# A change to a kernel

A Trainium2 kernel in raw Bass. Each change is traced through the code before it is run; then its result is given, and at the end why.

## The inputs

From the reference program:

~~~python
kernel_name = 'mk_adaln_d1_jaxref_r8_8dd2cb'
~~~

The reference program's inputs, by name, type and shape:

~~~text
L0_attn_feature: float32 [32, 256, 128]
L0_attn_wq_w: float32 [128, 128]
L0_attn_wq_b: float32 [128]
L0_attn_w2_w: float32 [128]
L0_attn_w2_b: float32 [1]
L0_attn_ln_g: float32 [128]
L0_attn_ln_b: float32 [128]
L0_ffn_router_w: float32 [128, 8]
L0_ffn_router_b: float32 [8]
L0_ffn_W1: float32 [8, 128, 512]
L0_ffn_b1: float32 [8, 512]
L0_ffn_W2: float32 [8, 512, 128]
L0_ffn_b2: float32 [8, 128]
L0_c: float32 [32, 128]
L0_wmod: float32 [128, 768]
~~~

## The kernel

This version passes the check below. Parts that the changes do not touch are left out, as marked.

~~~python
from contextlib import ExitStack
import concourse.bass as bass
from concourse import mybir
F32 = mybir.dt.float32
I32 = mybir.dt.int32
U32 = mybir.dt.uint32
ALU = mybir.AluOpType
ACT = mybir.ActivationFunctionType
AX = mybir.AxisListType
B, T, D = 32, 256, 128
W = 64
TB = 16
NBLK = T // TB
NSLOT = W // TB
G, GB = 4, B // 4
E, F = 8, 512
FC = F // 128
TOK = B * TB
NTOK = B * T
NROWT = NBLK * G
NSCAN = NBLK - NSLOT
LN_EPS = 1e-5
NFIRST = B // 4
MASKED = -1e37
TAKEN = -3e38
Q32 = 32
BY_QUADRANT = [g * GB + b8 for b8 in range(GB) for g in range(G)]
BY_QUADRANT_KEYS = [(g * GB + b8, k) for b8 in range(GB) for k in range(2) for g in range(G)]
CHUNKS = ((0, 6, 56), (6, 4, 42), (10, 3, 32), (13, 3, 32))
TILE0 = [sum(c[2] for c in CHUNKS[:n]) for n in range(len(CHUNKS))]
NTILES = sum(c[2] for c in CHUNKS)
MAXB = max(c[1] for c in CHUNKS)
MAXR = G * MAXB
MAXT = max(c[2] for c in CHUNKS)
RING = 8
LEAD = 5
WRING = 4
for _blk0, _nb, _nt in CHUNKS:
    assert _nt >= 2 * G * _nb + E - 1
SEGMENTS = ((0, 3, None, 0, None), (3, 7, 0, 14, None), (7, 10, 1, 14, 0), (10, 12, 2, 16, 1))
TAIL = ((3, 32, (10, 11, 12)),)
TICKS = 21
STEP0 = 2
NEXT_Q = STEP0 + 8
STREAMS = {}
def _streams():
# ... lines 47 to 49 left out
    for key, c, k, times in plan:
        STREAMS[key] = (c, k, times, tile, tuple(uses), tuple(w_uses))
# ... lines 52 to 59 left out
    for key, c, k, times in plan:
        WORD0[key] = word
        PACK.setdefault(c, (word, packed(k), k * times // packed(k)))
        word += k * times // packed(k)
    return word
def ring_uses(k, q, ring=RING):
    return (k - q + ring - 1) // ring
OUT, HIDDEN, RELU, OUTPUT, DONE = 1, 2, 3, 4, 5
def packed(k):
    return min(k // 2, 8)
CHUNK_USES = {}
WORD0, PACK = {}, {}
NWORDS = _streams()
def adaln_block_kernel(nc, feature, wq_w, wq_b, w2_w, w2_b, ln_g, ln_b, router_w, router_b,
                       W1, b1, W2, b2, c, wmod, out):
    h2_dram = nc.dram_tensor("h2_dram", [NTOK, D], F32, kind="Internal").ap()
    y_dram = nc.dram_tensor("y_dram", [1 + 2 * NTOK + 128 * NTILES + RING, D], F32, kind="Internal").ap()
    with ExitStack() as ctx:
        def sb(name, shape, dtype=F32):
            return ctx.enter_context(nc.sbuf_tensor(name, shape, dtype))
        def sem(name):
            return ctx.enter_context(nc.semaphore(name))
        ps_h = ctx.enter_context(nc.psum_tensor("ps_h", [128, 2, 512], F32))
        ps_y = ctx.enter_context(nc.psum_tensor("ps_y", [128, 512], F32))
        ps_x = ctx.enter_context(nc.psum_tensor("ps_x", [128, 512], F32))
        ps_wide = ctx.enter_context(nc.psum_tensor("ps_wide", [128, 1024], F32))
        ps_scan = ctx.enter_context(nc.psum_tensor("ps_scan", [128, 512], F32))
        ps_epi = ctx.enter_context(nc.psum_tensor("ps_epi", [128, 512], F32))
# ... lines 88 to 90 left out
        w2_sb = sb("w2_sb", [128, E, FC, D])
# ... lines 92 to 146 left out
        ones = sb("ones", [128, 128])
# ... lines 148 to 172 left out
        experts = sb("experts", [128, NWORDS], U32)
# ... lines 174 to 178 left out
        hid = sb("hid", [128, 2, FC, 128])
        y_out = sb("y_out", [128, RING, D])
# ... lines 181 to 184 left out
        b2_sb = sb("b2_sb", [128, E, D])
# ... lines 186 to 219 left out
        s_router = sem("s_router")
# ... lines 221 to 287 left out
        s_rank = sem("s_rank")
        s_hi = sem("s_hi")
        s_oh = sem("s_oh")
        s_tab = sem("s_tab")
        s_tabs = sem("s_tabs")
        s_xg = [sem(f"s_xg{q}") for q in range(RING)]
        s_xTp = sem("s_xTp")
        s_xT = sem("s_xT")
        s_w1c = [sem(f"s_w1c{q}") for q in range(WRING)]
        s_b2z = sem("s_b2z")
        s_h1 = sem("s_h1")
        s_hid = sem("s_hid")
        s_y = sem("s_y")
        s_yo = sem("s_yo")
        s_give = [sem(f"s_give{q}") for q in range(RING)]
        s_yc = [sem(f"s_yc{b}") for b in range(2)]
        s_cmb = sem("s_cmb")
        s_res = sem("s_res")
        s_out = [sem(f"s_out{b}") for b in range(2)]
        block = ctx.enter_context(nc.Block())
        def wait_apart(eng, semaphore, value):
            value = value if isinstance(value, int) else eng.snap(value)
            eng.wait_ge(s_const, 1)
            eng.wait_ge(semaphore, value)
        def load_rows(eng, n):
            eng.dma_start(rows_in[n % 4], feature[4 * n:4 * (n + 1)].rearrange("b (h p) d -> p (b h) d", p=128)
                          ).then_inc(s_x2[n % 4], 16)
        def norm_banks(n):
            return (ps_x, ps_y) if n % 2 == 0 else (ps_scan, ps_epi)
        @block.sync
        def _(sp):
# ... lines 319 to 324 left out
            sp.dma_start(wqb_col[:, :], wq_b.rearrange("(d a) -> d a", a=1)).then_inc(s_attn_w, 16)
            sp.dma_start(w2_col[:, :], w2_w.rearrange("(d a) -> d a", a=1)).then_inc(s_attn_w, 16)
            sp.dma_start(w2b_col[:, :], w2_b.rearrange("(d a) -> d a", a=1).to_broadcast([128, 1])
                         ).then_inc(s_attn_w, 16)
            sp.dma_start(lng_bc, ln_g.rearrange("(a d) -> a d", a=1).to_broadcast([128, D])).then_inc(s_attn_w, 16)
            sp.dma_start(lnb_bc, ln_b.rearrange("(a d) -> a d", a=1).to_broadcast([128, D])).then_inc(s_attn_w, 16)
            sp.dma_start(rw_sb[:, :], router_w).then_inc(s_router, 16)
            sp.dma_start(rb_sb[:, :], router_b.rearrange("(a e) -> a e", a=1).to_broadcast([128, E])
                         ).then_inc(s_router, 16)
            sp.wait_ge(s_b2z, 1)
            sp.dma_start(b2_sb[0:1, :, :], b2.rearrange("(a e) d -> a e d", a=1)).then_inc(s_router, 16)
            for b in range(B):
                g, b8 = b // GB, b % GB
                sp.dma_start(x_sb[TB * b8:TB * (b8 + 1), :, g, :],
                             feature[b].rearrange("(k t) d -> t k d", t=TB)).then_inc(s_x, 16)
            for n in range(4, NFIRST):
                sp.wait_ge(s_xt1, n - 3)
                load_rows(sp, n)
            for e in range(E):
                sp.dma_start(w2_sb[:, e, :, :], W2[e].rearrange("(c p) d -> p c d", p=128)).then_inc(s_w2, 16)
            def store_values(s):
                slot = s % NSLOT
                sp.wait_ge(s_v, 2 * s + 2)
                for g in range(G):
                    row = Q32 * g + TB * (slot % 2)
                    sp.dma_start(ring_rows[row:row + TB, slot // 2, :, :],
                                 v_rows[Q32 * g:Q32 * g + TB, :, :]).then_inc(s_ring, 16)
            def store_h2(blk):
                sp.wait_ge(s_h2r, blk + 1)
                sp.dma_start(h2_dram[TOK * blk:TOK * (blk + 1), :].rearrange("(g p) d -> p g d", p=128),
                             h2_row[:, :, :]).then_inc(s_h2st, 16)
            def load_results(blk):
                b = blk % 2
                for n, (blk0, _, _) in enumerate(CHUNKS):
                    if blk == blk0:
                        for q in range(RING):
                            sp.wait_ge(s_give[q], 16 * CHUNK_USES[n][q] + 16)
                if blk >= 2:
                    sp.wait_ge(s_out[b], 16 * G * (blk // 2))
                else:
                    sp.wait_ge(s_shift, 1)
                for k in range(2):
                    rows = 1 + k * NTOK + TOK * blk
                    sp.dma_start(yc[:, b, k, :, :],
                                 y_dram[rows:rows + TOK, :].rearrange("(g p) d -> p g d", p=128)
                                 ).then_inc(s_yc[b], 16)
            def store_result(blk):
                sp.wait_ge(s_res, blk + 1)
                for g in range(G):
                    sp.dma_start(out[GB * g:GB * (g + 1), TB * blk:TB * (blk + 1), :],
                                 yc[:, blk % 2, 0, g, :]).then_inc(s_out[blk % 2], 16)
            def rows_stored(blocks):
                sp.wait_ge(s_ring, 16 * G * blocks + ROWS0)
                sp.sem_inc(s_rows, 1)
            w_taken_by = [None] * WRING
            w_word = [None]
            def load_weights(key, n):
                chunk, k, _, tile0, _, _ = STREAMS[key]
                m = packed(k)
                if n % m == 0:
                    at = WORD0[key] + n // m
                    w_word[0] = sp.value_load(experts[0:1, at:at + 1], min_val=0, max_val=8 ** m - 1)
                q = n % k % WRING
                if w_taken_by[q] is not None:
                    sp.wait_ge(s_h1, w_taken_by[q] + 1 + SEED2)
                w_taken_by[q] = tile0 + n
                e = w_word[0] // 8 ** (n % m) % 8
                sp.dma_start(w1_cur[:, q, :], W1[bass.ds(e, 1), :, :].rearrange("a d f -> d (a f)")
                             ).then_inc(s_w1c[q], 16)
            def begin_weights(key):
                sp.wait_ge(s_tabs, STREAMS[key][0] + 1)
                for n in range(WLEAD):
                    load_weights(key, n)
# ... lines 398 to 400 left out
            for n_seg, (s0, s1, chunk, k, comb) in enumerate(SEGMENTS):
# ... lines 402 to 404 left out
                for s in range(s0, s1):
                    first = None if comb is None else CHUNKS[comb][0] + 2 * (s - s0)
                    if first is not None:
                        load_results(first)
                        load_results(first + 1)
                    for t in range(TICKS):
                        n = (s - s0) * k + t + WLEAD
                        if key and t < k and n < (s1 - s0) * k:
                            load_weights(key, n)
                        if first is not None and t == 10:
                            store_result(first)
                        if t == 15:
                            store_h2(s + NSLOT - 1)
                    if first is not None:
                        store_result(first + 1)
                    store_values(s)
                    rows_stored(s + 1)
            store_h2(NBLK - 1)
            for n_tail in range(len(TAIL)):
                key = ("tail", n_tail)
                begin_weights(key)
                for n in range(WLEAD, STREAMS[key][1]):
                    load_weights(key, n)
            rest = range(TAIL[0][2][0], NBLK)
            for blk in rest[:2]:
                load_results(blk)
            for blk in rest:
                store_result(blk)
                if blk + 2 in rest:
                    load_results(blk + 2)
            sp.wait_ge(s_ring, 16 * G * NSCAN + ROWS0)
            sp.wait_ge(s_h2st, 16 * NBLK + SEED)
            for b in range(2):
                sp.wait_ge(s_out[b], 16 * G * (NBLK // 2))
            for q in range(RING):
                sp.wait_ge(s_give[q], 16 * CHUNK_USES[len(CHUNKS) - 1][q] + 16)
        @block.gpsimd
        def _(pool):
            n = [0]
            def order(ins):
                ins.then_inc(s_pool, 1)
                n[0] += 1
                pool.wait_ge(s_pool, n[0])
            order(pool.memset(ident[:, :], 0.0))
            order(pool.affine_select(out=ident[:, :], in_=ident[:, :], compare_op=ALU.not_equal, fill=1.0,
                                     base=0, pattern=[[-1, 128]], channel_multiplier=1))
            pool.sem_inc(s_ident, 1)
            pool.memset(b2_sb[:, :, :], 0.0).then_inc(s_b2z, 1)
            order(pool.memset(mask[:, :, :], 0.0))
            order(pool.memset(below[:, :], 1.0))
            order(pool.memset(diag[:, :], 0.0))
            order(pool.memset(unit[:, :], 0.0))
            order(pool.memset(q_blk[:, :, :], 0.0))
            order(pool.memset(r_pad[:, 0:TB, :], 0.0))
            order(pool.memset(r_pad[:, TB, :], 1.0))
            order(pool.memset(coef_bd[:, :, :, :], 0.0))
            order(pool.memset(own_g[:, :], 0.0))
# ... lines 462 to 511 left out
            for q in range(RING):
                row = 1 + 2 * NTOK + 128 * NTILES + q
                pool.dma_start(y_dram[row:row + 1, :], y_out[0:1, q, :]).then_inc(s_give[q], 16)
            def rstd_of(n_th):
                pool.wait_ge(s_mvv, n_th * G)
                pool.tensor_tensor(rstd[:, :], mv[:, :, 1], eps_t[:, 0:G], ALU.add).then_inc(s_var, 1)
                pool.tensor_tensor(nmean[:, :], mv[:, :, 0], minus1[:, :], ALU.mult).then_inc(s_var, 1)
                pool.wait_ge(s_var, 3 * n_th - 1)
                pool.tensor_tensor(rstd[:, :], rstd[:, :], mhalf[:, 0:G], ALU.pow).then_inc(s_var, 1)
                pool.wait_ge(s_var, 3 * n_th)
                pool.tensor_tensor(nmr[:, :], nmean[:, :], rstd[:, :], ALU.mult).then_inc(s_rs, 1)
            taken_by = [None] * RING
            def gather(key, n):
                chunk, k, _, tile0, _, _ = STREAMS[key]
                blk0, nb, _ = CHUNKS[chunk]
                q = n % k % RING
                if taken_by[q] is not None:
                    pool.wait_ge(s_xTp, taken_by[q] + 1)
                taken_by[q] = tile0 + n
                pool.indirect_dma_start(xg[:, q, :], None, h2_dram[0:TOK * (blk0 + nb), :],
                                        bass.IndirectOffsetOnAxis(take_row[:, tile0 + n:tile0 + n + 1], 0)
                                        ).then_inc(s_xg[q], 16)
            def scatter(key, n):
                _, k, _, tile0, _, _ = STREAMS[key]
                q = n % k % RING
                pool.wait_ge(s_yo, tile0 + n + 1 + SEED2)
                pool.indirect_dma_start(y_dram, bass.IndirectOffsetOnAxis(give_row[:, tile0 + n:tile0 + n + 1], 0),
                                        y_out[:, q, :], None).then_inc(s_give[q], 16)
            def begin(key):
                pool.wait_ge(s_tabs, STREAMS[key][0] + 1)
                blk0, nb, _ = CHUNKS[STREAMS[key][0]]
                pool.wait_ge(s_h2st, 16 * (blk0 + nb) + SEED)
                for n in range(LEAD):
                    gather(key, n)
            def body(blk, key, it):
                k, times = STREAMS[key][1:3] if key else (0, 0)
                for t in range(TICKS if blk is not None else k + DONE + 1):
                    if blk is not None and t == 1:
                        rstd_of(2 * blk + 1)
                    if blk is not None and t == EPI_NORM - 1:
                        rstd_of(2 * blk + 2)
                    if t < k and it * k + t + LEAD < k * times:
                        gather(key, it * k + t + LEAD)
                    if 0 <= t - DONE < k:
                        scatter(key, it * k + t - DONE)
# ... lines 557 to 569 left out
        def _(act):
# ... lines 571 to 588 left out
            def tanh_values(blk, slot, done):
                wait_apart(act, s_yT, blk + SEED)
                wait_apart(act, s_vT, done)
                act.activation(gate_T[:, :].rearrange("p (b t) -> p b t", t=TB),
                               ring_T[:, :, bass.ds(slot * TB, TB)], ACT.Tanh).then_inc(s_tanh, 1)
            def scale_attn(blk, groups):
                if 0 in groups:
                    act.wait_ge(s_rs, 2 * blk + 1)
                for g in groups:
                    act.activation(z_sb[:, g, :], ps_epi[:, D * g:D * (g + 1)], ACT.Identity,
                                   scale=rstd[:, g:g + 1], bias=nmr[:, g:g + 1]).then_inc(s_z, 1)
            def normalise(blk, g):
                if g == 0:
                    wait_apart(act, s_rs, 2 * blk + 2)
                act.activation(z_sb[:, g, :], x_sb[:, blk, g, :], ACT.Identity,
                               scale=rstd[:, g:g + 1], bias=nmr[:, g:g + 1]).then_inc(s_xn, 1)
            def h2_cols(blk):
                act.wait_ge(s_h2ps, blk + 1)
                act.activation(h2_T[:, :], ps_epi[:, :], ACT.Copy).then_inc(s_h2, 1)
            def top_exp(blk):
                act.wait_ge(s_rt, blk * N_RT + RT_DTOP)
                act.activation(etop, dtop, ACT.Exp).then_inc(s_etop, 1)
            def queries_out(s):
                act.wait_ge(s_q_ps, s + 1)
                act.activation(q_blk[:, :, 0:TB], ps_scan[:, :].rearrange("p (b t) -> p b t", t=TB), ACT.Identity,
                               scale=w2_col[:, 0:1], bias=wqb_w2[:, 0:1]).then_inc(s_q, 1)
            def window_exp(s):
                act.wait_ge(s_cen, s + 1)
                act.activation(prob[:, :, :], score[:, :, :], ACT.Exp).then_inc(s_p, 1)
            def zero_exp(s):
                act.activation(z_zero, m_old, ACT.Exp, scale=-1.0, bias=w2b_col[:, 0:1]).then_inc(s_ez, 1)
            def old_rows(s):
                act.wait_ge(s_o_ps, s + 1 + SEED)
                act.activation(o_rows[:, :, :], ps_wide[:, :].rearrange("p (b d) -> p b d", d=D),
                               ACT.Copy).then_inc(s_o, 1)
            def values_out(s, half):
                act.wait_ge(s_v_ps, 2 * s + 1 + half)
                if half == 0:
                    act.wait_ge(s_ring, 16 * G * s + ROWS0)
                act.activation(v_rows[:, 4 * half:4 * half + 4, :],
                               ps_wide[:, 512 * half:512 * (half + 1)].rearrange("p (b d) -> p b d", d=D),
                               ACT.Copy).then_inc(s_v, 1)
            def step_exp(s, j):
                act.wait_ge(s_max, s * TB + j + 1)
                act.activation(wgt[:, j, 0:j + 1], cross[:, 0:j + 1, j], ACT.Exp,
                               bias=neg_max[:, j:j + 1]).then_inc(s_e, 1)
            def tile_cols(n, i):
                act.wait_ge(s_xTp, n + i + 1)
                act.wait_ge(s_h1, n + i + 1)
                act.activation(x_T[:, i % 2, :], ps_x[:, 0:128], ACT.Copy).then_inc(s_xT, 1)
            def relu(n, i, e):
                act.wait_ge(s_h1, n + i + 1 + SEED2)
                act.wait_ge(s_y, n + i + 1)
                for f in range(FC):
                    m = act.activation(hid[:, i % 2, f, :], ps_h[:, i % 2, 128 * f:128 * (f + 1)], ACT.Relu,
                                       bias=b1_sb[:, e, f:f + 1])
                m.then_inc(s_hid, 1)
            def tile_out(n, i, used):
                act.wait_ge(s_y, n + i + 1 + SEED2)
                act.wait_ge(s_give[i % RING], 16 * used + 16)
                act.activation(y_out[:, i % RING, :], ps_y[:, 0:128], ACT.Copy).then_inc(s_yo, 1)
            def body(s, blk, done, scan, key, it, n):
                k = STREAMS[key][1] if key else 0
                m = packed(k)
                words = [act.value_load(experts[0:1, bass.ds(it * (k // m) + WORD0[key] + w, 1)], min_val=0,
                                        max_val=8 ** m - 1) for w in range(k // m)] if k else []
                for t in range(TICKS if blk is not None else k + DONE + 1):
                    if scan:
                        if STEP0 <= t < STEP0 + TB:
                            step_exp(s, t - STEP0)
                    i = t - DONE
                    if 0 <= i < k:
                        tile_out(n, i, STREAMS[key][4][i % RING] + it * ring_uses(k, i % RING) + i // RING)
                    if scan:
                        if t == STEP0 + 2:
                            old_rows(s)
                        if t == NEXT_Q:
                            queries_out(s + 1)
                    if blk is not None:
                        if t == STEP0 + TB:
                            top_exp(blk)
                            if done is not None:
                                tanh_values(blk + 1, (blk + 1) % NSLOT, done)
                        if t in (STEP0, STEP0 + 1):
                            scale_attn(blk, range(2 * (t - STEP0), 2 * (t - STEP0) + 2))
                        if EPI_NORM <= t < EPI_NORM + G:
                            normalise(blk, t - EPI_NORM)
                        if t == EPI_LOGITS:
                            h2_cols(blk)
                    if scan and t == STEP0 + TB:
                        window_exp(s + 1)
                        zero_exp(s + 1)
                        for half in range(2):
                            values_out(s, half)
                    if 0 <= t - OUT < k:
                        tile_cols(n, t - OUT)
                    i = t - RELU
                    if 0 <= i < k:
                        relu(n, i, words[i // m] // 8 ** (i % m) % 8)
# ... lines 688 to 701 left out
            for n in range(len(TAIL)):
                key = ("tail", n)
                act.wait_ge(s_tabs, STREAMS[key][0] + 1)
                body(None, None, None, False, key, 0, STREAMS[key][3])
        @block.tensor
        def _(pe):
# ... lines 708 to 723 left out
            def transpose_groups(dst, src, sem_done):
                for g in range(G):
                    m = pe.transpose(dst[:, 128 * g:128 * (g + 1)], src[:, 128 * g:128 * (g + 1)], ident[:, :])
                m.then_inc(sem_done, 1)
# ... lines 728 to 737 left out
            for half in range(2):
                if half:
                    pe.wait_ge(s_ring, 1)
                else:
                    pe.wait_ge(s_vT, SEED2)
                    pe.wait_ge(s_pro, PRO_GATES)
                for b in range(B):
# ... lines 745 to 748 left out
            def y_to_rows(blk):
                pe.wait_ge(s_yT, blk + 1 + SEED)
                transpose_groups(ps_epi, y_T, s_ytok)
            def h2_to_cols(blk):
                pe.wait_ge(s_h2r, blk + 1)
                for g in range(G):
                    m = pe.transpose(ps_epi[:, 128 * g:128 * (g + 1)], h2_row[:, g, :], ident[:, :])
                m.then_inc(s_h2ps, 1)
            def logits(blk):
                pe.wait_ge(s_h2, blk + 1)
                for g in range(G):
                    m = pe.matmul(ps_epi[:, E * g:E * (g + 1)], h2_T[:, 128 * g:128 * (g + 1)], rw_sb[:, :],
                                  start=True, stop=True)
                m.then_inc(s_lg, 1)
            def queries(s):
                pe.wait_ge(s_r, s * N_R + SEED)
                pe.matmul(ps_scan[:, :], wq_sb[:, :], h_T[:, (s + NSLOT) % NBLK, :], start=True,
                          stop=True).then_inc(s_q_ps, 1)
            def scores(s):
                pe.wait_ge(s_q, s + 1)
                wait_apart(pe, s_vT, 2 * s + SEED2)
                for b in BY_QUADRANT:
                    g, b8 = b // GB, b % GB
                    m = pe.matmul(ps_scan[Q32 * g:Q32 * (g + 1), W * b8:W * (b8 + 1)], q_blk[:, b, :],
                                  ring_T[:, b, :], start=True, stop=True)
                m.then_inc(s_s_ps, 1)
            def cross_scores(s):
                wait_apart(pe, s_pT, s + 1)
                for b, k in BY_QUADRANT_KEYS:
                        g, b8 = b // GB, b % GB
                        quad = slice(Q32 * g, Q32 * (g + 1))
                        m = pe.matmul(ps_scan[quad, TB * b8:TB * (b8 + 1)], s_T[quad, b8, k, :],
                                      prob_T[quad, b8, k, 0:TB], start=(k == 0), stop=(k == 1))
                m.then_inc(s_r_ps, 1)
            def weigh_old(s):
                wait_apart(pe, s_rows, s + 1)
                for b, k in BY_QUADRANT_KEYS:
                        g, b8 = b // GB, b % GB
                        quad = slice(Q32 * g, Q32 * (g + 1))
                        m = pe.matmul(ps_wide[quad, D * b8:D * (b8 + 1)], prob_T[quad, b8, k, :],
                                      ring_rows[quad, k, b8, :], start=(k == 0), stop=(k == 1))
                m.then_inc(s_o_ps, 1)
            def values_cols(s):
                for half in range(2):
                    wait_apart(pe, s_coef, 2 * s + 1 + half)
                    if half == 0:
                        pe.wait_ge(s_o, s + 1)
                    for b8 in range(4 * half, 4 * half + 4):
                        at = 512 * half + G * TB * (b8 % 4)
                        m = pe.matmul(ps_wide[:, at:at + G * TB], o_rows[:, b8, :],
                                      coef_bd[:, b8, :, 0:TB], start=True, stop=True)
                    m.then_inc(s_vT_ps, 1)
            def values_rows(s, half):
                for b8 in range(4 * half, 4 * half + 4):
                    m = pe.matmul(ps_wide[:, D * b8:D * (b8 + 1)], coef_bd[:, b8, :, :], o_rows[:, b8, :],
                                  start=True, stop=True)
                m.then_inc(s_v_ps, 1)
            def route(n):
# ... lines 807 to 810 left out
                pe.matmul(ps_epi[:, 256:256 + E * nr], ones[:, :], pick[:, 0:nr, :], start=True,
                          stop=True).then_inc(s_rank, 1)
                for m in range(2 * t0, 2 * (t0 + nr)):
                    q, c, r = m // 4, m // 2 % 2, m % 2
# ... lines 815 to 817 left out
                pe.wait_ge(s_tabs, n + 1)
            def tile_transpose(n, i, used):
                pe.wait_ge(s_xg[i % RING], 16 * used + 16)
                pe.wait_ge(s_xT, n + i + 1)
                pe.transpose(ps_x[:, 0:128], xg[:, i % RING, :], ident[:, :]).then_inc(s_xTp, 1)
            def tile_hidden(n, i, used):
                pe.wait_ge(s_xT, n + i + 1 + SEED)
                pe.wait_ge(s_w1c[i % WRING], 16 * used + 16)
                pe.wait_ge(s_hid, n + i + 1)
                for f in range(FC):
                    m = pe.matmul(ps_h[:, i % 2, 128 * f:128 * (f + 1)], w1_cur[:, i % WRING, 128 * f:128 * (f + 1)],
                                  x_T[:, i % 2, :], start=True, stop=True)
                m.then_inc(s_h1, 1)
            def tile_output(n, i, e):
                pe.wait_ge(s_hid, n + i + 1 + SEED2)
                pe.wait_ge(s_yo, n + i + SEED2)
                for f in range(FC):
                    pe.matmul(ps_y[:, 0:128], hid[:, i % 2, f, :], w2_sb[:, e, f, :], start=(f == 0), stop=False)
                pe.matmul(ps_y[:, 0:128], ones[:, :], b2_sb[:, e, :], start=False, stop=True).then_inc(s_y, 1)
            pe.wait_ge(s_attn_w, 16 * 6)
            pe.wait_ge(s_router, 16 * 3)
            pe.wait_ge(s_w2, 16 * E)
            def body(s, blk, scan, key, it, n):
                k = STREAMS[key][1] if key else 0
                m = packed(k)
                words = [pe.value_load(experts[0:1, bass.ds(it * (k // m) + WORD0[key] + w, 1)], min_val=0,
                                       max_val=8 ** m - 1) for w in range(k // m)] if k else []
                for t in range(TICKS if blk is not None else k + DONE + 1):
                    if scan:
                        if t == 1:
                            cross_scores(s)
                            weigh_old(s)
                        if t == NEXT_Q:
                            queries(s + 1)
                        if t == STEP0 + TB:
                            values_cols(s)
                            scores(s + 1)
                            for half in range(2):
                                values_rows(s, half)
                    if blk is not None:
                        if t == 0:
                            if scan:
                                pe.wait_ge(s_cen, s + 1)
                            y_to_rows(blk)
                        if t == EPI_COLS:
                            h2_to_cols(blk)
                        if t == EPI_LOGITS:
                            logits(blk)
                    i = t - HIDDEN
                    if 0 <= i < k:
                        tile_hidden(n, i, STREAMS[key][5][i % WRING] + it * ring_uses(k, i % WRING, WRING)
                                    + i // WRING)
                    i = t - OUTPUT
                    if 0 <= i < k:
                        tile_output(n, i, words[i // m] // 8 ** (i % m) % 8)
                    if t < k:
                        tile_transpose(n, t, STREAMS[key][4][t % RING] + it * ring_uses(k, t % RING) + t // RING)
# ... lines 875 to 891 left out
        def _(dve):
            n = [0]
            def order(ins):
                ins.then_inc(s_pro, 1)
                n[0] += 1
                dve.wait_ge(s_pro, n[0])
# ... lines 898 to 923 left out
            def first_stats(k):
                dve.wait_ge(s_x2[k % 4], 16 * (k // 4 + 1))
                for i in range(8):
                    m = dve.bn_stats(st_all[:, 8 * k + i, :], rows_in[k % 4][:, i, :])
                m.then_inc(s_st1, 1)
                dve.wait_ge(s_st1, k + 1)
                for i in range(8):
                    m = dve.bn_aggr(mv_all[:, 8 * k + i, :], st_all[:, 8 * k + i, :])
                m.then_inc(s_mv1, 1)
            def first_scale(k):
                dve.wait_ge(s_rstd1, 2 * k + 2)
                for i in range(8):
                    n_th = 8 * k + i
                    m = dve.tensor_scalar(rows_in[k % 4][:, i, :], rows_in[k % 4][:, i, :], mv_all[:, n_th, 0:1],
                                          rstd_all[:, n_th:n_th + 1], ALU.subtract, ALU.mult)
                m.then_inc(s_xn1, 1)
            first_stats(0)
            first_stats(1)
            def clip(dst, src):
                order(dve.tensor_copy(ga_sb, src))
                order(dve.scalar_tensor_tensor(ga_abs, ga_sb, -1.0, ga_sb, ALU.mult, ALU.max))
                order(dve.tensor_scalar(ga_abs, ga_abs, 0.25, None, ALU.max))
                order(dve.tensor_scalar(ga_sgn, ga_sb, 0.0, 2.0, ALU.is_ge, ALU.mult))
                order(dve.scalar_tensor_tensor(dst, ga_sgn, -1.0, ga_abs, ALU.add, ALU.mult))
# ... lines 948 to 975 left out
            def gate_h(blk):
                dve.wait_ge(s_tanh, blk + 1)
                dve.scalar_tensor_tensor(y_T[:, :], gate_T[:, :], 1.0, h_T[:, blk, :], ALU.add,
                                         ALU.mult).then_inc(s_yT, 1)
            def norm_stats(src, n_th):
                for g in range(G):
                    m = dve.bn_stats(stats[:, g, :], src(g))
                m.then_inc(s_st, 1)
                dve.wait_ge(s_st, n_th)
                dve.tensor_copy(idle[:, :], stats[:, G - 1, 0:1])
                for g in range(G):
                    dve.bn_aggr(mv[:, g, :], stats[:, g, :]).then_inc(s_mvv, 1)
            def stats_attn(blk):
                dve.wait_ge(s_ytok, blk + 1)
                norm_stats(lambda g: ps_epi[:, D * g:D * (g + 1)], blk + 1)
            def epilogue(p, blk):
                if p % 2:
                    return
                g = (p - P_SCALE) % 8 // 2
                if P_SCALE <= p < P_SCALE + 8:
                    dve.wait_ge(s_z, G * blk + g + 1)
                    dve.tensor_tensor(z_sb[:, g, :], z_sb[:, g, :], g_scale[:, g, :], ALU.mult).then_inc(s_zg, 1)
                g = p % 8 // 2
                if P_RES <= p < P_RES + 8:
                    dve.wait_ge(s_zg, G * blk + g + 1)
                    dve.tensor_tensor(x_sb[:, blk, g, :], z_sb[:, g, :], x_sb[:, blk, g, :], ALU.add).then_inc(s_x1, 1)
                if P_STATS <= p < P_STATS + 8:
                    wait_apart(dve, s_x1, G * blk + g + 1)
                    dve.bn_stats(stats[:, g, :], x_sb[:, blk, g, :]).then_inc(s_st2, 1)
                if P_AGGR <= p < P_AGGR + 8:
                    if g == 0:
                        dve.wait_ge(s_st2, G * blk + G)
                        dve.tensor_copy(idle[:, :], stats[:, G - 1, 0:1])
                    dve.bn_aggr(mv[:, g, :], stats[:, g, :]).then_inc(s_mvv, 1)
                g = (p - P_MOD) % 8 // 2
                if P_MOD <= p < P_MOD + 8:
                    dve.wait_ge(s_xn, G * blk + g + 1)
                    dve.tensor_tensor(z_sb[:, g, :], z_sb[:, g, :], cb_row[:, g, :], ALU.mult).then_inc(s_h2a, 1)
                if P_SHIFT <= p < P_SHIFT + 8:
                    if g == 0:
                        dve.wait_ge(s_h2st, 16 * blk + SEED)
                    dve.wait_ge(s_h2a, G * blk + g + 1)
                    m = dve.tensor_tensor(h2_row[:, g, :], z_sb[:, g, :], sb_row[:, g, :], ALU.add)
                    if g == G - 1:
                        m.then_inc(s_h2r, 1)
            def over_e(v):
                return v.unsqueeze(2).to_broadcast([128, G, E])
            def over_g(v):
                return v.unsqueeze(1).to_broadcast([128, G, E])
            def route_a(blk):
                k = [0]
                def step(ins):
                    ins.then_inc(s_rt, 1)
                    k[0] += 1
                    dve.wait_ge(s_rt, blk * N_RT + k[0])
# ... lines 1031 to 1046 left out
            def route_b(blk):
                k = [RT_DTOP]
                def step(ins, last=False):
                    ins.then_inc(s_rt, 1)
                    k[0] += 1
                    if not last:
                        dve.wait_ge(s_rt, blk * N_RT + k[0])
# ... lines 1054 to 1060 left out
            def route(n):
# ... lines 1062 to 1066 left out
                def step(ins):
                    ins.then_inc(s_route, 1)
                    n_route[0] += 1
                    dve.wait_ge(s_route, n_route[0])
# ... lines 1071 to 1117 left out
                in_words = exp_f[:, 0:nt].rearrange("p (w i) -> p w i", i=m)
                step(dve.tensor_tensor(in_words, in_words, pow8[:, 0:m].unsqueeze(1).to_broadcast([128, words, m]),
                                       ALU.mult))
                step(dve.tensor_reduce(word_f[:, 0:words], in_words, AX.X, ALU.add))
                step(dve.tensor_copy(experts[:, word0:word0 + words], word_f[:, 0:words]))
                dve.wait_ge(s_tab, 2 * (t0 + nr))
                number, less, second, empty, away = (tab[:, k, 0:nt] for k in range(5))
                step(dve.tensor_copy(number, ps_epi[:, 0:nt]))
                step(dve.tensor_scalar(less, number, -1.0, 0.0, ALU.add, ALU.max))
                step(dve.tensor_scalar(second, number, float(NTOK), -float(NTOK), ALU.is_gt, ALU.mult))
                step(dve.tensor_tensor(take_row[:, tiles], less, second, ALU.add))
                step(dve.tensor_scalar(empty, number, 0.0, 128.0 * TILE0[n], ALU.is_equal, ALU.mult))
                step(dve.tensor_tensor(less, number, empty, ALU.add))
                step(dve.tensor_scalar(second, number, 0.0, None, ALU.is_equal))
                step(dve.tensor_tensor(away, second, spare[:, 0:nt], ALU.mult))
                dve.tensor_tensor(give_row[:, tiles], away, less, ALU.add).then_inc(s_tabs, 1)
                dve.wait_ge(s_tabs, n + 1)
            def combine(i, blk, b, half):
                g = i % G
                y1, y2 = yc[:, b, 0, g, :], yc[:, b, 1, g, :]
                if i == 0:
                    dve.wait_ge(s_yc[b], 32 * half + 32)
                if i >= G:
                    dve.wait_ge(s_cmb, 15 * blk + i - G + 1)
                if i < G:
                    dve.tensor_scalar(y1, y1, g1_all[:, bass.ds(blk * G + g, 1)], None, ALU.mult).then_inc(s_cmb, 1)
                elif i < 2 * G:
                    dve.scalar_tensor_tensor(y1, y2, g2_all[:, bass.ds(blk * G + g, 1)], y1, ALU.mult,
                                             ALU.add).then_inc(s_cmb, 1)
                elif i < 3 * G:
                    dve.tensor_tensor(y1, y1, g_ffn[:, g, :], ALU.mult).then_inc(s_cmb, 1)
                else:
                    m = dve.tensor_tensor(y1, y1, x_sb[:, blk, g, :], ALU.add)
                    m.then_inc(s_cmb if i < 4 * G - 1 else s_res, 1)
            def window_max(s):
                dve.wait_ge(s_s_ps, s + 1)
# ... lines 1154 to 1166 left out
            def window_sum(s):
                dve.wait_ge(s_p, s + SEED + 1)
                dve.wait_ge(s_o_ps, s + SEED)
                dve.transpose(prob_T[:, :, :, :].rearrange("p b k i -> p (b k) i"),
                              prob[:, :, :].rearrange("p b (k c) -> p (b k) c", c=Q32)).then_inc(s_pT, 1)
                dve.tensor_scalar(m_rel, m_old, w2b_col[:, 0:1], None, ALU.subtract).then_inc(s_sm, 1)
                dve.wait_ge(s_sm, s * N_SM + 4)
                dve.tensor_tensor(tmp_d[:, :, :], diag[:, :].unsqueeze(2).to_broadcast([128, TB, GB]),
                                  m_rel.unsqueeze(1).to_broadcast([128, TB, GB]), ALU.mult).then_inc(s_sm, 1)
                dve.tensor_reduce(z_part, prob[:, :, :], AX.X, ALU.add).then_inc(s_sm, 1)
                dve.wait_ge(s_sm, s * N_SM + 6)
                dve.wait_ge(s_ez, s + 1)
                dve.tensor_tensor(r_pad[:, TB, 0:GB], z_part, z_zero, ALU.add).then_inc(s_sm, 1)
            def build_system(s):
                dve.wait_ge(s_r_ps, s + 1)
                r_v = ps_scan[:, 0:GB * TB].rearrange("p (b j) -> p j b", j=TB)
                dve.tensor_tensor(tmp_r[:, :, :], r_v, below[:, :].unsqueeze(2).to_broadcast([128, TB, GB]),
                                  ALU.mult).then_inc(s_r, 1)
                dve.wait_ge(s_r, s * N_R + SEED + 1)
                dve.wait_ge(s_sm, (s + 1) * N_SM)
                dve.tensor_tensor(r_pad[:, 0:TB, 0:GB], tmp_r[:, :, :], tmp_d[:, :, :], ALU.add).then_inc(s_r, 1)
                dve.wait_ge(s_r, s * N_R + SEED + 2)
                dve.transpose(cross[:, :, :], r_pad[:, :, :]).then_inc(s_r, 1)
                dve.wait_ge(s_r, s * N_R + SEED + 3)
                dve.tensor_copy(cross[:, 0:TB, TB], cross[:, TB, 0:TB]).then_inc(s_cross, 1)
            def step_max(s, j):
                if j == 0:
                    dve.wait_ge(s_cross, s + 1)
                else:
                    dve.wait_ge(s_col, s * TB + j)
                dve.tensor_reduce(neg_max[:, j:j + 1], cross[:, 0:j + 1, j], AX.X, ALU.max,
                                  negate=True).then_inc(s_max, 1)
            def step_mix(s, j, place):
                dve.wait_ge(s_e, s * TB + j + 1)
                if j:
                    dve.wait_ge(s_row, s * TB + j)
                dve.scalar_tensor_tensor(prod[:, TB, 0:j + 1], wgt[:, j, 0:j + 1], 1.0, cross[:, 0:j + 1, TB],
                                         ALU.mult, ALU.mult, accum_out=col[:, TB:TB + 1]).then_inc(s_zsum, 1)
                dve.tensor_tensor(prod[:, 0:TB, 0:j + 1], cross[:, 0:j + 1, 0:TB].rearrange("p l i -> p i l"),
                                  wgt[:, j, 0:j + 1].unsqueeze(1).to_broadcast([128, TB, j + 1]),
                                  ALU.mult).then_inc(s_prod, 1)
                dve.wait_ge(s_zsum, s * TB + j + 1)
                dve.reciprocal(z_inv, col[:, TB:TB + 1]).then_inc(s_sum, 1)
                place(4 * j + 1)
                dve.wait_ge(s_prod, s * TB + j + 1)
                dve.tensor_reduce(col[:, 0:TB], prod[:, 0:TB, 0:j + 1], AX.X, ALU.add).then_inc(s_sum, 1)
                place(4 * j + 2)
                dve.wait_ge(s_sum, 2 * (s * TB + j + 1))
                dve.tensor_scalar(cross[:, j, 0:TB + 1], col[:, :], z_inv, None, ALU.mult).then_inc(s_col, 1)
                place(4 * j + 3)
            def step_row(s, j):
                dve.scalar_tensor_tensor(cross[:, 0:j + 1, j], wgt[:, j, 0:j + 1], z_inv,
                                         unit[:, TB - 1 - j:TB], ALU.mult, ALU.mult).then_inc(s_row, 1)
            def coefficients(s):
                dve.wait_ge(s_row, s * TB + TB)
                dve.transpose(coef[:, :, :], cross[:, 0:TB, :]).then_inc(s_coef_T, 1)
                dve.wait_ge(s_coef_T, s + 1)
                for half in range(2):
                    some = slice(4 * half, 4 * half + 4)
                    dve.tensor_tensor(coef_bd[:, some, :, 0:TB].rearrange("p b g l -> p g b l"),
                                      coef[:, :, some].rearrange("p l b -> p b l").unsqueeze(1).to_broadcast(
                                          [128, G, 4, TB]),
                                      own_g[:, :].unsqueeze(2).unsqueeze(3).to_broadcast([128, G, 4, TB]),
                                      ALU.mult).then_inc(s_coef, 1)
            def values_cols(s, half):
                wait_apart(dve, s_vT_ps, 2 * s + 1 + half)
                some = slice(4 * half, 4 * half + 4)
                dve.tensor_copy(ring_T[:, :, bass.ds((s % NSLOT) * TB, TB)].rearrange(
                                    "p (g b) t -> p g b t", g=G)[:, :, some, :],
                                ps_wide[:, 512 * half:512 * half + 4 * G * TB].rearrange(
                                    "p (b g t) -> p g b t", g=G, t=TB)
                                ).then_inc(s_vT, 1)
            dve.wait_ge(s_router, 16 * 3)
            dve.wait_ge(s_const, 1)
            dve.wait_ge(s_shift, 1)
            def body(s, blk, scan, key, it, n, comb, more=True):
                k = STREAMS[key][1] if key else 0
                def place(p):
                    if blk is not None and p < 4 * TB:
                        epilogue(p, blk)
                    if p % 2 and p // 32 < len(comb):
                        combine(p % 32 // 2, *comb[p // 32])
                for t in range(TICKS if blk is not None else k + DONE):
                    j = t - STEP0
                    if scan and t == 1:
                        window_sum(s)
                    if blk is not None and t == 1:
                        stats_attn(blk)
                    if scan and t == 1:
                        build_system(s)
                    if scan and 0 <= j < TB:
                        step_max(s, j)
                        if j:
                            step_row(s, j - 1)
                        place(4 * j)
                        step_mix(s, j, place)
                    elif j >= 0 and not scan:
                        for p in range(4):
                            place(4 * j + p)
                    if scan and j == TB:
                        dve.wait_ge(s_col, s * TB + TB)
                        step_row(s, TB - 1)
                        coefficients(s)
                    if blk is not None and j == TB:
                        route_a(blk)
                    if scan and j == TB:
                        values_cols(s, 0)
                        values_cols(s, 1)
                    if blk is not None and j == TB:
                        route_b(blk)
                        if more:
                            gate_h(blk + 1)
                    if scan and j == TB:
                        window_max(s + 1)
            gate_h(0)
# ... lines 1282 to 1304 left out
SEED = 1
SEED2 = 2
WLEAD = 3
ROWS0 = 2
PRO_SILU, PRO_CT, PRO_GATES = 3, 4, 19
RT_DTOP, N_RT = 13, 16
N_SM, N_R = 7, 3
EPI_NORM = STEP0 + 8
EPI_COLS = STEP0 + 14
EPI_LOGITS = STEP0 + 15
P_SCALE, P_RES, P_STATS, P_AGGR, P_MOD, P_SHIFT = 4, 8, 16, 24, 40, 48
_INS = ['L0_attn_feature', 'L0_attn_wq_w', 'L0_attn_wq_b', 'L0_attn_w2_w', 'L0_attn_w2_b', 'L0_attn_ln_g',
        'L0_attn_ln_b', 'L0_ffn_router_w', 'L0_ffn_router_b', 'L0_ffn_W1', 'L0_ffn_b1', 'L0_ffn_W2',
        'L0_ffn_b2', 'L0_c', 'L0_wmod']
_OUTS = [((32, 256, 128), 'float32')]
def kernel(**inputs):
# ... lines 1321 to 1326 left out
    for name in _INS:
        a = _np.ascontiguousarray(inputs[name])
        arrays[f"in_{name}_dram"] = a
        args.append(nc.dram_tensor(f"in_{name}_dram", a.shape, _mybir.dt.from_np(a.dtype), kind="ExternalInput").ap())
    for i, (shape, dtype) in enumerate(_OUTS):
        dt = _mybir.dt.from_np(_np.dtype(dtype))
        args.append(nc.dram_tensor(f"out_{i}_dram", shape, dt, kind="ExternalOutput").ap())
# ... lines 1334 to 1338 left out
~~~

## The check

Each version is built for the chip and then run in the instruction-level simulator with its race detector on. The run must end, and the outputs must be finite and agree with the reference within bounds. A version can fail by a data race, a semaphore race, a deadlock, NaN or inf, wrong values, a read of memory that it has not written, or a refusal by the build. The simulator fills memory that was never written with NaN and refuses most reads of bytes that still belong to an earlier tile.

## Change 1, to the kernel above

~~~diff
--- before.py
+++ after.py
@@ -294,7 +294,7 @@
         s_xTp = sem("s_xTp")
         s_xT = sem("s_xT")
         s_w1c = [sem(f"s_w1c{q}") for q in range(WRING)]
-        s_b2z = sem("s_b2z")
+        s_yb = sem("s_yb")
         s_h1 = sem("s_h1")
         s_hid = sem("s_hid")
         s_y = sem("s_y")
@@ -331,8 +331,8 @@
             sp.dma_start(rw_sb[:, :], router_w).then_inc(s_router, 16)
             sp.dma_start(rb_sb[:, :], router_b.rearrange("(a e) -> a e", a=1).to_broadcast([128, E])
                          ).then_inc(s_router, 16)
-            sp.wait_ge(s_b2z, 1)
-            sp.dma_start(b2_sb[0:1, :, :], b2.rearrange("(a e) d -> a e d", a=1)).then_inc(s_router, 16)
+            sp.dma_start(b2_sb[:, :, :], b2.rearrange("(a e) d -> a e d", a=1).to_broadcast([128, E, D])
+                         ).then_inc(s_router, 16)
             for b in range(B):
                 g, b8 = b // GB, b % GB
                 sp.dma_start(x_sb[TB * b8:TB * (b8 + 1), :, g, :],
@@ -422,10 +422,18 @@
             store_h2(NBLK - 1)
             for n_tail in range(len(TAIL)):
                 key = ("tail", n_tail)
+                blocks = TAIL[n_tail][2]
                 begin_weights(key)
+                for blk in blocks[:2]:
+                    load_results(blk)
                 for n in range(WLEAD, STREAMS[key][1]):
                     load_weights(key, n)
-            rest = range(TAIL[0][2][0], NBLK)
+                    if n >= 13 and (n - 13) % 8 == 0 and (n - 13) // 8 < len(blocks):
+                        blk = blocks[(n - 13) // 8]
+                        store_result(blk)
+                        if blk + 2 in blocks:
+                            load_results(blk + 2)
+            rest = range(CHUNKS[-1][0], NBLK)
             for blk in rest[:2]:
                 load_results(blk)
             for blk in rest:
@@ -449,7 +457,6 @@
             order(pool.affine_select(out=ident[:, :], in_=ident[:, :], compare_op=ALU.not_equal, fill=1.0,
                                      base=0, pattern=[[-1, 128]], channel_multiplier=1))
             pool.sem_inc(s_ident, 1)
-            pool.memset(b2_sb[:, :, :], 0.0).then_inc(s_b2z, 1)
             order(pool.memset(mask[:, :, :], 0.0))
             order(pool.memset(below[:, :], 1.0))
             order(pool.memset(diag[:, :], 0.0))
@@ -534,7 +541,7 @@
             def scatter(key, n):
                 _, k, _, tile0, _, _ = STREAMS[key]
                 q = n % k % RING
-                pool.wait_ge(s_yo, tile0 + n + 1 + SEED2)
+                pool.wait_ge(s_yb, tile0 + n + 1)
                 pool.indirect_dma_start(y_dram, bass.IndirectOffsetOnAxis(give_row[:, tile0 + n:tile0 + n + 1], 0),
                                         y_out[:, q, :], None).then_inc(s_give[q], 16)
             def begin(key):
@@ -832,8 +839,9 @@
                 pe.wait_ge(s_hid, n + i + 1 + SEED2)
                 pe.wait_ge(s_yo, n + i + SEED2)
                 for f in range(FC):
-                    pe.matmul(ps_y[:, 0:128], hid[:, i % 2, f, :], w2_sb[:, e, f, :], start=(f == 0), stop=False)
-                pe.matmul(ps_y[:, 0:128], ones[:, :], b2_sb[:, e, :], start=False, stop=True).then_inc(s_y, 1)
+                    m = pe.matmul(ps_y[:, 0:128], hid[:, i % 2, f, :], w2_sb[:, e, f, :], start=(f == 0),
+                                  stop=(f == FC - 1))
+                m.then_inc(s_y, 1)
             pe.wait_ge(s_attn_w, 16 * 6)
             pe.wait_ge(s_router, 16 * 3)
             pe.wait_ge(s_w2, 16 * E)
@@ -1132,6 +1140,10 @@
                 step(dve.tensor_tensor(away, second, spare[:, 0:nt], ALU.mult))
                 dve.tensor_tensor(give_row[:, tiles], away, less, ALU.add).then_inc(s_tabs, 1)
                 dve.wait_ge(s_tabs, n + 1)
+            def tile_bias(n, i, e):
+                dve.wait_ge(s_yo, n + i + 1 + SEED2)
+                dve.tensor_tensor(y_out[:, i % RING, :], y_out[:, i % RING, :], b2_sb[:, e, :],
+                                  ALU.add).then_inc(s_yb, 1)
             def combine(i, blk, b, half):
                 g = i % G
                 y1, y2 = yc[:, b, 0, g, :], yc[:, b, 1, g, :]
@@ -1241,12 +1253,19 @@
             dve.wait_ge(s_shift, 1)
             def body(s, blk, scan, key, it, n, comb, more=True):
                 k = STREAMS[key][1] if key else 0
+                m = packed(k)
+                words = [dve.value_load(experts[0:1, bass.ds(it * (k // m) + WORD0[key] + w, 1)], min_val=0,
+                                        max_val=8 ** m - 1) for w in range(k // m)] if k else []
                 def place(p):
                     if blk is not None and p < 4 * TB:
                         epilogue(p, blk)
                     if p % 2 and p // 32 < len(comb):
                         combine(p % 32 // 2, *comb[p // 32])
-                for t in range(TICKS if blk is not None else k + DONE):
+                def bias(i):
+                    if 0 <= i < k:
+                        tile_bias(n, i, words[i // m] // 8 ** (i % m) % 8)
+                ticks = TICKS if blk is not None else k + DONE + 1
+                for t in range(ticks):
                     j = t - STEP0
                     if scan and t == 1:
                         window_sum(s)
@@ -1259,10 +1278,15 @@
                         if j:
                             step_row(s, j - 1)
                         place(4 * j)
+                        bias(t - DONE - 1)
                         step_mix(s, j, place)
                     elif j >= 0 and not scan:
                         for p in range(4):
                             place(4 * j + p)
+                    if not (scan and 0 <= j < TB):
+                        bias(t - DONE - 1)
+                    if t == ticks - 1:
+                        bias(t - DONE)
                     if scan and j == TB:
                         dve.wait_ge(s_col, s * TB + TB)
                         step_row(s, TB - 1)
~~~

### Trace

1. The diff, in order.
 - `s_b2z` goes and `s_yb` comes, so the semaphore total is equal.
 - SP: the b2 load fills `b2_sb[:, :, :]` by broadcast and drops its wait. It is still one +16 on `s_router`.
 - SP tail: results of blocks 10, 11, 12 are loaded and stored among the tail's weight loads. `rest` becomes `range(13, 16)`.
 - Pool: the `b2_sb` memset goes. `scatter` waits on `s_yb` at `tile0 + n + 1`.
 - PE: the `ones` x `b2_sb` matmul goes. `stop` moves to f = 3, and that matmul carries the `s_y` increment.
 - DVE: `tile_bias` adds `b2_sb[:, e, :]` into `y_out` in place and increments `s_yb`. `body` gains `words`, `bias` and one tick when blk is None.

2. Who writes `b2_sb` before its first read? The source is [1, E, D] broadcast to [128, E, D], so all partitions are written. DVE passes `dve.wait_ge(s_router, 16 * 3)` before its bodies. The Trainium skill's DMA page says that only the full increments mean landed data; three DMAs give 48, so all three have landed. The memset had only zeroed rows 1 to 127 for the `ones` product, and PE reads `b2_sb` no more. Closed.

3. Arithmetic. Before, sum over partitions of ones * b2_sb gave b2[e] on each row. Now the same b2[e] is added to each of the 128 rows. Accumulation: f=0 has start, f=3 has stop, four matmuls in one group. `s_y` rises once per tile on the last matmul, and matmuls complete in order. The operands of the add are all SBUF, fp32, starting at partition 0, which is legal for DVE with no quadrant split.

4. The `y_out` cycle. ACT: `act.wait_ge(s_give[i % RING], 16 * used + 16)`, write, `s_yo` +1. DVE: `dve.wait_ge(s_yo, n + i + 1 + SEED2)`; the existing PE wait `n + i + SEED2` for tile i-1 shows the seed is 2, so this is tile i's own increment. DVE then gives `s_yb` = tile + 1, unseeded, and Pool waits for that. Tile 0: `s_yo` 3, `s_yb` 1. Tile 8 on slot 0: ACT waits for tile 0's scatter, which followed its `s_yb`. No write meets the in-place add. `ps_y` may be overwritten once `s_yo` rises, and DVE does not touch it.

5. Does each tile get exactly one bias? k=14, 21 ticks: `bias(t - 6)` gives 0 to 13 at t=6 to 19. At t=20 the candidates 14 and 15 are rejected. k=16: t=20 gives 14, then `if t == ticks - 1` gives 15. Tail k=32: ticks = 38, so t=37 gives 31, and the extra 32 is rejected. In scan ticks 2 to 17 the call sits before `step_mix`, and `not (scan and 0 <= j < TB)` excludes the second call. Totals are 56, 42, 32, 32, in tile order, which matches `s_yb`.

6. Expert words. `experts[0:1, ...]` is written by DVE `route`, whose last printed line waits on `s_tabs`, so the load in `body` comes after if route precedes it. m=7 gives two words, m=8 gives two, the tail gives four, the same expressions as ACT and PE. k=0 leaves `words` empty and never divides. The calls of DVE `body` are left out; its signature already had `it` and `n`, now first used. No line shows wrong values passed. Whether DVE registers suffice for the added words cannot be counted from the printed lines.

7. Can the new DVE wait close a cycle in a scan step? Take t=10: DVE has issued `step_max(8)` before bias(4). Bias(4) needs ACT tick 9 `tile_out(4)`, PE tick 8 `tile_output(4)`. ACT tick 9 needs only `step_max(7)`. The slot was released by the previous trip. Pool tick 9 runs `rstd_of(2 * blk + 2)` after scatter(3) of tick 8, which needs bias(3) at DVE t=9. The statistics that rstd needs are issued at place p=30, also t=9. ACT's normalise at tick 10 follows that, and DVE first needs it at p=40, t=12. No loop.

8. Late ticks. At t=18, bias(12) comes before `coefficients` and `route_a`. It needs ACT tick 17's `tile_out(12)`, placed before that tick's `h2_cols`, and PE tick 16, whose `h2_to_cols` needs P_SHIFT at p=54, t=15. At t=19, bias(13) needs PE tick 17, after `logits`, which waits on ACT tick 17. At t=20, tiles 14 and 15 need PE ticks 18 and 19; PE tick 18 waits for `s_coef` and `s_vT` from DVE tick 18, already issued, and ACT tick 18's `window_exp` needs `window_max(s + 1)`, also issued at DVE t=18. Closed.

9. First trip into combine. At s=7 `load_results(0)` waits for chunk 0's scatters, all biased by the end of the k=14 body. DVE waits at t=2, before any bias of this step. `store_result(first)` at SP t=10 needs combine p=31, DVE t=9. SP has by then loaded weights up to n=13 (the t=10 load precedes the store), beyond what bias(3) needs. The second block is loaded at step start.

10. Tail cycle, where DVE now holds back scatters. Combine of block 10 is p 0 to 31, t=2 to 9; block 11 is t=10 to 17; block 12 is t=18 to 25, provided the left-out DVE call passes TAIL's blocks as `comb`; the not-scan `place` loop with blk None serves exactly this. SP loads 10 and 11 after three weights. At n=13 the load waits for tile 9's `s_h1`, then store 10 needs DVE t=9, which has needed tiles up to 3 only. Load 12 follows, before DVE t=18 can require more than bias 11. Store 11 at n=21 needs DVE t=17, tiles to 11. Store 12 at n=29 needs DVE t=25, bias at most 19. Each lies below the weights already loaded. In turn tile 25's hidden pass needs `tile_out(21)` or so, scatter 13, bias 13 at t=19, which needs load 12, issued at n=13. Closed.

11. Counts in the tail. Load 12 (b=0) waits `s_out[0]` 64*6=384: blocks 0 to 10 even, six stored. Load 13 (b=1) waits 384: 1 to 11 odd, six. Load 14 waits 448: block 12 stored at n=29. Load 15 waits 448: block 13 stored in the `rest` loop. Block 13 equals `CHUNKS[-1][0]` and waits for every give. Block 10 waits for chunk 2's gives, issued in the segment before. Later scatters of chunk 3 address other rows of `y_dram`, as chunk 1's did beside chunk 0's reads. One slot never has two scatters in flight, since ACT waits for the earlier one, so the count is unambiguous.

12. Weighing. No fault follows from printed lines. The riskiest new access is DVE's in-place update of `y_out` between ACT's write and Pool's scatter; `pool.wait_ge(s_yb, tile0 + n + 1)` with ACT's `s_give` wait closes it. The riskiest wait order is the tail, closed by the loads of blocks 10 and 11 put before the weight loop and that of block 12 issued in it at n=13. What remains open is the left-out DVE calls and register use. The forecast is a pass.

Verdict before the run: it passes the check (chance of passing: 83 in 100).

### Result

The version passed the check. It also gave the right result on a Trainium2 chip.

## Why change 1 passed

A near version failed with a data race:

~~~text
PsumBankConflict: PSUM bank conflict (core 0): PE WRITE(ps_y) and the earlier DVE READ(ps_y) both use PSUM bank 2, partitions 0-31, and nothing orders them: the earlier instruction is DVE instruction #1048 and engine PE is only synchronized with DVE instructions through #1034.
Prior Instruction I-14367 : DVE TensorTensor out=[dt.float32@y_out_set:[[1024, 128], [1, 128]]] in=[dt.float32@ps_y_set:[[512, 128], [1, 128]], dt.float32@b2_sb_set:R[DVE_tmp_14374][[1024, 128], [1, 128]]] op=AluOpType.add  update:S[s_yo]++1
[cut]
~~~

From that version to this one (the hunks that bear on the fault; 6 others are left out):

~~~diff
--- before.py
+++ after.py
@@ -642,4 +651,8 @@
                                        bias=b1_sb[:, e, f:f + 1])
                 m.then_inc(s_hid, 1)
+            def tile_out(n, i, used):
+                act.wait_ge(s_y, n + i + 1 + SEED2)
+                act.wait_ge(s_give[i % RING], 16 * used + 16)
+                act.activation(y_out[:, i % RING, :], ps_y[:, 0:128], ACT.Copy).then_inc(s_yo, 1)
             def body(s, blk, done, scan, key, it, n):
                 k = STREAMS[key][1] if key else 0
@@ -822,8 +838,8 @@
             def tile_output(n, i, e):
                 pe.wait_ge(s_hid, n + i + 1 + SEED2)
-                pe.wait_ge(s_yo, n + i + 1)
+                pe.wait_ge(s_yo, n + i + SEED2)
                 for f in range(FC):
-                    m = pe.matmul(ps_y[:, 256 * (i % 2):256 * (i % 2) + 128], hid[:, i % 2, f, :], w2_sb[:, e, f, :],
-                                  start=(f == 0), stop=(f == FC - 1))
+                    m = pe.matmul(ps_y[:, 0:128], hid[:, i % 2, f, :], w2_sb[:, e, f, :], start=(f == 0),
+                                  stop=(f == FC - 1))
                 m.then_inc(s_y, 1)
             pe.wait_ge(s_attn_w, 16 * 6)
@@ -1125,9 +1141,8 @@
                 dve.tensor_tensor(give_row[:, tiles], away, less, ALU.add).then_inc(s_tabs, 1)
                 dve.wait_ge(s_tabs, n + 1)
-            def tile_out(n, i, used, e):
-                dve.wait_ge(s_y, n + i + 1 + SEED2)
-                dve.wait_ge(s_give[i % RING], 16 * used + 16)
-                dve.tensor_tensor(y_out[:, i % RING, :], ps_y[:, 256 * (i % 2):256 * (i % 2) + 128], b2_sb[:, e, :],
-                                  ALU.add).then_inc(s_yo, 1)
+            def tile_bias(n, i, e):
+                dve.wait_ge(s_yo, n + i + 1 + SEED2)
+                dve.tensor_tensor(y_out[:, i % RING, :], y_out[:, i % RING, :], b2_sb[:, e, :],
+                                  ALU.add).then_inc(s_yb, 1)
             def combine(i, blk, b, half):
                 g = i % G
~~~

The change moves the bias add from PE to DVE, and the easiest place to break is the single PSUM bank of `ps_y`, [128, 512] fp32, 2 KiB per partition. Here ACT alone drains it in the tile path with `tile_out`. Its increment takes `s_yo` to tile + 1 + `SEED2`. PE's `pe.wait_ge(s_yo, n + i + SEED2)` is therefore met only when tile i-1 has been read out. DVE adds the bias in SBUF: after `dve.wait_ge(s_yo, n + i + 1 + SEED2)` it updates `y_out`. Pool scatters only after `pool.wait_ge(s_yb, tile0 + n + 1)`.

The near version had DVE read `ps_y` directly. It alternated columns by `256 * (i % 2)` and loosened PE's wait to `n + i + 1`. With a seed of 2, that value covers only tile i-2. PE could write tile i while DVE still read tile i-1 from the other half of the same bank. The message reports this: a PE write and an earlier DVE read of `ps_y`, bank 2, with DVE instruction #1048 unordered because PE is synchronized only through #1034. Its DVE instruction is the bias add that increments `s_yo`.

The deciding rule is in the message and in the Trainium skill's PSUM page: engines must be ordered per bank and quadrant, and disjoint columns do not help.

The trace in hindsight. The forecast was right. Step 4 decided it: it placed PE's wait at tile i-1 and saw that DVE leaves `ps_y` alone, although step 12 ranked `y_out` as riskier.

Step 10 has two false counts. "needed tiles up to 3 only": in the non-scan branch the `place` calls precede `bias`, so store 10 needs biases up to 2. "tiles to 11": store 11 needs biases up to 10. Both errors are on the safe side.

The pass settles, for the checker, the doubts about left-out DVE calls and register use in steps 6 and 10, and the chip run gave the right result. Step 11's "address other rows" rested on the partly left-out `route`.

To carry over. When a PSUM reader moves to another engine or a buffer is split into column halves, recount the writer's wait with its seed. Halves of one bank do not allow the writer to run a tile ahead of the reader.
